# A change to a kernel

A Trainium2 kernel in Tile for eight cores. Each change is traced through the code before it is run; then its result is given, and at the end why.

## The inputs

From the reference program:

~~~python
kernel_name = 'mk_vit_tower_d1_tok_img1024_r4_e47d9e'
~~~

The reference program's inputs, by name, type and shape, before any split over the cores:

~~~text
x: bfloat16 [64, 3, 96, 96]
L0_tok_cls_token: bfloat16 [1, 1, 256]
L0_tok_cls_pos_embedding: bfloat16 [1, 1, 256]
L0_tok_ln1_g: bfloat16 [768]
L0_tok_ln1_b: bfloat16 [768]
L0_tok_W: bfloat16 [768, 256]
L0_tok_bias: bfloat16 [256]
L0_tok_ln2_g: bfloat16 [256]
L0_tok_ln2_b: bfloat16 [256]
L0_attn_Wqkv: bfloat16 [256, 768]
L0_attn_bqkv: bfloat16 [768]
L0_attn_Wout: bfloat16 [256, 256]
L0_attn_bout: bfloat16 [256]
L0_ffn_W1: bfloat16 [1024, 256]
L0_ffn_b1: bfloat16 [1024]
L0_ffn_W2: bfloat16 [256, 1024]
L0_ffn_b2: bfloat16 [256]
~~~

## The kernel

This version passes the check below. Parts that the changes do not touch are left out, as marked.

~~~python
from contextlib import ExitStack
import numpy as np
import ml_dtypes
import concourse.bass as bass
import concourse.tile as tile
from concourse import mybir
from concourse.libnrt import PhysicalAddress
from concourse.replica_groups import get_dma_mask_from_physical
ACT = mybir.ActivationFunctionType
ALU = mybir.AluOpType
AX = mybir.AxisListType
F32 = mybir.dt.float32
BF = mybir.dt.bfloat16
EPS = 1e-5
MAGIC = 12582912.0
B, NT, D, NH = 8, 37, 256, 16
TOK = B * NT
TILES = [(0, 111), (111, 111), (222, 74)]
PAD = 27
def input_shard_spec():
    return {"x": (("core_a", "core_b", "hbm"), None, None, None)}
def _tables():
# ... lines 23 to 27 left out
    pe = np.concatenate([np.sin(xv), np.cos(xv), np.sin(yv), np.cos(yv)], axis=1)
    pe37 = np.concatenate([np.zeros((1, 256)), pe], axis=0)
    inv = 1.0 / (f32(10000.0) ** (np.arange(0, 16, 2, dtype=f32) / f32(16)))
    fr = np.arange(37, dtype=f32)[:, None] * inv[None]
    emb = np.concatenate([fr, fr], axis=1)
# ... lines 33 to 38 left out
    nsel = -(p[:, None] == 1).astype(f32)
    cf = np.concatenate([cosT, sinT, hm, pe111, nsel], axis=1).astype(f32)
# ... lines 41 to 46 left out
    cb = np.concatenate([np.eye(128), rows, cosT, sinT], axis=1).astype(ml_dtypes.bfloat16)
    return cf, cb
def _phys_on_chip(arm, rank):
    want = arm.logical - arm.logical % 8 + rank
    base = arm.pa.phys - arm.pa.phys % 8
    for k in range(8):
        pa = PhysicalAddress.from_phys(base + k, arm.pa.node_id)
        if pa.to_logical() == want:
            return pa
    raise AssertionError
def kernel(tc, ins, outs):
    nc = tc.nc
    pe, ve, act, gp, sp = nc.tensor, nc.vector, nc.scalar, nc.gpsimd, nc.sync
    cf_np, cb_np = _tables()
    cf_d = nc.inline_tensor(cf_np, name="cf_table")
    cb_d = nc.inline_tensor(cb_np, name="cb_table")
    x, out = ins["x"], outs[0]
    A = lambda n: ins[n]
    out_rows = out[:, :, :].rearrange("b n d -> (b n) d")
    with (
        tc.sbuf_pool(name="sb", bufs=1) as sb,
        tc.psum_pool(name="pm", bufs=2) as pm,
        tc.psum_pool(name="pw", bufs=1) as pw,
        ExitStack() as phase,
    ):
        act.preload_act_table_set("natural_log_exp_and_others")
        def S(shape, dt, name):
            return sb.tile(shape, dt, name=name)
        def P(shape, dt=F32):
            return pm.tile(shape, dt, name="mm")
# ... lines 77 to 82 stand in the diff
        g1 = S([128, 2, 3], BF, "g1")
        bl1 = S([128, 2, 3], BF, "bl1")
        cb = S([128, cb_np.shape[1]], BF, "cb")
        cf = S([128, cf_np.shape[1]], F32, "cf")
        xv = x.rearrange("b c (t r) w -> c b t (r w)", r=8)
        onesb = S([128, 512], BF, "onesb")
        ve.memset(onesb[:], 1.0)
        sp.dma_start(out=Wt[:].rearrange("p t c d -> p t (c d)"), in_=A("L0_tok_W").rearrange("(t p c) d -> p t (c d)", p=128, c=3))
        act.dma_start(out=cb[:], in_=cb_d[:, :])
        sp.dma_start(out=X[:, 0, :], in_=xv[0])
        act.dma_start(out=X[:, 1, :], in_=xv[1])
# ... lines 94 to 121 stand in the diff
        cosH, sinH = cb[:, 350:387], cb[:, 387:424]
        cosT, sinT, hm = cf[:, 0:37], cf[:, 37:74], cf[:, 74:82]
        peT = cf[0:111, 82:338]
        nsel = cf[0:2, 338:339]
        ones1 = onesb[0:1, 0:128]
        ones2 = onesb[0:2, 0:111]
        onesc = onesb[:, 0:1]
        epsc = S([128, 1], F32, "epsc")
        ve.memset(epsc[:], EPS)
        XP = TOK + 37
        xT = S([128, 6, XP], BF, "xT")
        xsq = S([128, 6, XP], BF, "xsq")
        ve.memset(xT[:].rearrange("p k (b n) -> p k b n", n=NT)[:, :, :, 0:1], 0.0)
        for t_ in (xT, xsq):
            ve.memset(t_[:, :, TOK:], 0.0)
        aT = S([128, 2, TOK + PAD], BF, "aT")
        qT = S([128, 2, TOK + PAD], BF, "qT")
        kT = S([128, 2, TOK + PAD], BF, "kT")
        for t_ in (aT, qT, kT):
            ve.memset(t_[:, :, TOK:], 0.0)
        km = S([128, 2, 8, TOK + PAD], BF, "km")
# ... lines 143 to 207 stand in the diff
                for j in range(6):
                    pe.matmul(stp[:, k_, i : i + 1], lhsT=t_[:, j, 111 * i : 111 * i + 111], rhs=onesc, start=(j == 0), stop=(j == 5))
        sums = S([111, 3], F32, "sums")
        ve.tensor_copy(out=sums[:], in_=stp[:, 0, :])
        musq = S([111, 3], F32, "musq")
# ... lines 213 to 301 stand in the diff
            Wf = (W1, W2)[w][:].rearrange("p a b -> p (a b)")
            k_ = slice(1024 * half, 1024 * half + 1024)
            ta, tb = TA[w]
            ve.tensor_scalar(out=ta[:], in0=Wf[:, k_], scalar1=TH[w][:, 0:1], scalar2=None, op0=ALU.is_gt)
            ve.tensor_scalar(out=tb[:], in0=Wf[:, k_], scalar1=TH[w][:, 1:2], scalar2=None, op0=ALU.is_lt)
            ve.tensor_tensor(out=TB[w][:, k_], in0=ta[:], in1=tb[:], op=ALU.subtract)
        T1T = S([128, 2, 1024], BF, "T1T")
        T2T = S([128, 8, 256], BF, "T2T")
        t1v = TB[0][:].rearrange("p (a b) -> p a b", a=8)
        t2v = TB[1][:].rearrange("p (a b) -> p a b", a=2)
        def turn1(a0, c):
            ps = P([128, 4, 128], BF)
            for a_ in range(4):
                pe.transpose(ps[:, a_, :], t1v[:, a0 + a_, 128 * c : 128 * c + 128], ident)
            act.copy(T1T[:, c, 128 * a0 : 128 * a0 + 512], ps[:].rearrange("p a b -> p (a b)"))
        def turn2(a_, k0):
            ps = P([128, 4, 128], BF)
# ... lines 319 to 327 stand in the diff
        def qk_mm(which, c):
            col = 256 * which + 128 * c
            r_ = []
            for Wm in (Wqkv, Wrot):
                t_ = pE.tile([128, 512], F32, name="z")[:, 0:TOK]
                for kk in range(2):
                    pe.matmul(t_, lhsT=Wm[:, kk, col : col + 128], rhs=aT[:, kk, 0:TOK], start=(kk == 0), stop=(kk == 1))
                r_.append(t_)
            return r_
        qk = {(w, c): qk_mm(w, c) for w, c in ((1, 0), (1, 1), (0, 0))}
        for c in range(2):
            j = 2 + c
            pq, pr = qk[1, c]
            t1, t2 = S([128, TOK], BF, f"t1{j}"), S([128, TOK], BF, f"t2{j}")
            ve.scalar_tensor_tensor(out=v_(t1[:]), in0=v_(pq), scalar=bqc[:, j : j + 1], in1=cosB, op0=ALU.add, op1=ALU.mult)
            ve.scalar_tensor_tensor(out=v_(t2[:]), in0=v_(pr), scalar=brc[:, j : j + 1], in1=sinB, op0=ALU.add, op1=ALU.mult)
            ve.tensor_tensor(out=kT[:, c, 0:TOK], in0=t1[:], in1=t2[:], op=ALU.add)
        qk[0, 1] = qk_mm(0, 1)
        QB = {}
        for c in range(2):
            for k, (src, bias) in enumerate(zip(qk[0, c], (bqc, brc))):
                QB[c, k] = S([128, TOK], BF, f"qb{c}{k}")
                act.activation(out=QB[c, k][:], in_=src, func=ACT.Identity, bias=bias[:, c : c + 1])
        for v in range(8):
            o_, i_, s_ = km[:, :, v, 0:TOK], kT[:, :, 0:TOK], hm[:, v : v + 1]
            if v in (1, 3, 5):
                act.activation(out=o_, in_=i_, func=ACT.Copy, scale=s_)
            elif v == 7:
                gp.tensor_scalar(out=o_, in0=i_, scalar1=s_, scalar2=1.0, op0=ALU.mult, op1=ALU.mult)
            else:
                ve.tensor_scalar(out=o_, in0=i_, scalar1=s_, scalar2=None, op0=ALU.mult)
        for c in range(2):
            t1, t2 = S([128, TOK], BF, f"t1{c}"), S([128, TOK], BF, f"t2{c}")
# ... lines 361 to 377 stand in the diff
        pA = phase.enter_context(tc.psum_pool(name="pA", bufs=1, reuse_waits="tile"))
        atT = S([128, 2, TOK], BF, "atT")
        NMT, AT, AN = {}, {}, {}
        def score(g):
            for c in range(2):
                Sp = pS.tile([128, 512], F32, name="Sp")
                for i in range(2):
                    b = 2 * g + i
                    pe.matmul(Sp[64 * i : 64 * i + 64, 0:296], lhsT=qT[:, c, NT * b : NT * b + 64], rhs=km[:, c, :, NT * b : NT * b + 37], start=True, stop=True)
                ve.tensor_reduce(out=NM[g][:, 8 * c : 8 * c + 8], in_=Sp[:, 0:296].rearrange("p (h n) -> p h n", n=NT), axis=AX.X, op=ALU.max, negate=True)
        def turn_max(g):
            ps = PW([128, 128], BF)
            pe.transpose(ps[:], NM[g][:], ident)
            NMT[g] = S([128, 128], BF, f"nmT{g}")
            act.copy(NMT[g][:], ps[:])
        def scoreT(g, i):
            b = 2 * g + i
            st = pT.tile([128, 8, NT], F32, name="st")
            for c in range(2):
                for v in range(8):
                    pe.matmul(st[64 * c : 64 * c + 64, v, :], lhsT=sel[:, 8 * c + v, :], rhs=NMT[g][:, 64 * i : 64 * i + 37], start=True, stop=False)
                    pe.matmul(st[64 * c : 64 * c + 37, v, :], lhsT=km[:, c, v, NT * b : NT * b + 37], rhs=qT[:, c, NT * b : NT * b + 37], start=False, stop=True)
            act.activation(out=PT[:, b, 0:296], in_=st[:].rearrange("p h n -> p (h n)"), func=ACT.Exp, scale=0.25)
        def pv(g):
            at = pA.tile([128, 8, 34], F32, name="at")
            for i in range(2):
                b = 2 * g + i
                for v in range(8):
                    pe.matmul(at[64 * i : 64 * i + 64, v, :], lhsT=PT[:, b, NT * v : NT * v + 64], rhs=Vb[:, b, v, :], start=True, stop=True)
            AT[g] = at
        def norm(g):
            atv = AT[g][:].rearrange("p v (c e) -> p c v e", e=17)
            rc = S([128, 2, 8], F32, f"rc{g}")
            ve.reciprocal(out=rc[:].unsqueeze(3), in_=atv[:, :, :, 16:17])
            an = S([128, 2, 8, 16], BF, f"an{g}")
            ve.tensor_tensor(out=an[:], in0=atv[:, :, :, 0:16], in1=rc[:].unsqueeze(3).to_broadcast([128, 2, 8, 16]), op=ALU.mult)
            AN[g] = an
        def turn_out(g):
            ps = PW([128, 2, 128], BF)
            for c in range(2):
                pe.transpose(ps[:, c, :], AN[g][:, c].rearrange("p v e -> p (v e)"), ident)
            act.copy(
# ... lines 420 to 553 stand in the diff
                root = _phys_on_chip(arm, 0)
                if r == 0:
                    cc.wait_entry_barrier(synchronizes=[])
                    total = sum(bin(get_dma_mask_from_physical(_phys_on_chip(arm, s).phys, root.phys)).count("1") for s in range(1, 8))
                    for i in range(3):
                        cc.wait_inc(cc.sems[i], total, acquire=[land[i][:]])
                else:
                    for i in range(3):
                        cc.remote_dma(
                            land[i][:, r - 1, :], O[i][:], remote_sem=cc.sems[i], pid=root.pnc, routing_id=root.rid,
                            dma_engine_mask=get_dma_mask_from_physical(arm.pa.phys, root.phys),
                        )
        for i, (t0, n) in enumerate(TILES):
            dst = out_rows[TOK:, :].rearrange("(r m) d -> m r d", m=TOK)[t0 : t0 + n]
            sp.dma_start(out=dst, in_=land[i][:])
~~~

## The check

Each version is built for the chip and then run in the instruction-level simulator with its race detector on. The run must end, and the outputs must be finite and agree with the reference within bounds. A version can fail by a data race, a semaphore race, a deadlock, NaN or inf, wrong values, a read of memory that it has not written, or a refusal by the build. The simulator fills memory that was never written with NaN and refuses most reads of bytes that still belong to an earlier tile. Tile gives a tile its slot at its first write; tiles of one tag take their slots in the order in which the code first writes them, while other ready work may be reordered; a deadlock over slots is found when the kernel is built.

## Change 1, to the kernel above

~~~diff
--- before.py
+++ after.py
@@ -77,6 +77,9 @@
         def PW(shape, dt=F32):
             return pw.tile(shape, dt, name="pw")
         pE = phase.enter_context(tc.psum_pool(name="pE", bufs=5))
+        ET = mybir.EngineType
+        man = ExitStack()
+        man.enter_context(tc.manual_schedule(engines={ET.PE, ET.DVE, ET.Activation, ET.Pool}))
         X = S([96, 3, 768], BF, "X")
         Xr = S([96, 3, 6, 128], BF, "Xr")
         Wt = S([128, 2, 3, 256], BF, "Wt")
@@ -94,28 +97,30 @@
         sp.dma_start(out=X[:, 2, :], in_=xv[2])
         gp.dma_start(out=g1[:], in_=A("L0_tok_ln1_g").rearrange("(t p c) -> p t c", p=128, c=3))
         gp.dma_start(out=bl1[:], in_=A("L0_tok_ln1_b").rearrange("(t p c) -> p t c", p=128, c=3))
-        vecs = {}
-        for n in ("L0_tok_bias", "L0_tok_ln2_g", "L0_attn_bout", "L0_ffn_b2"):
-            vecs[n] = S([1, 256], BF, "v" + n)
-            gp.dma_start(out=vecs[n][:], in_=A(n).rearrange("(o d) -> o d", o=1))
         v3 = S([3, 256], BF, "v3")
+        vecs = {n: S([1, 256], BF, "v" + n) for n in ("L0_tok_bias", "L0_tok_ln2_g", "L0_attn_bout", "L0_ffn_b2")}
+        bq6 = S([6, 128], BF, "bq6")
+        b1r = S([2, 1024], BF, "b1r")
+        Wqkv = S([128, 2, 768], BF, "Wqkv")
+        Wout = S([128, 2, 256], BF, "Wout")
+        W1 = S([128, 8, 256], BF, "W1")
+        W2 = S([128, 2, 1024], BF, "W2")
+        row = lambda n: A(n).rearrange("(o d) -> o d", o=1)
+        act.dma_start(out=vecs["L0_tok_bias"][:], in_=row("L0_tok_bias"))
+        sp.dma_start(out=vecs["L0_tok_ln2_g"][:], in_=row("L0_tok_ln2_g"))
         gp.dma_start(out=v3[0:1, :], in_=A("L0_tok_cls_token").rearrange("a o d -> (a o) d"))
         gp.dma_start(out=v3[1:2, :], in_=A("L0_tok_cls_pos_embedding").rearrange("a o d -> (a o) d"))
-        gp.dma_start(out=v3[2:3, :], in_=A("L0_tok_ln2_b").rearrange("(o d) -> o d", o=1))
-        bq6 = S([6, 128], BF, "bq6")
+        gp.dma_start(out=v3[2:3, :], in_=row("L0_tok_ln2_b"))
         gp.dma_start(out=bq6[:], in_=A("L0_attn_bqkv").rearrange("(o d) -> o d", d=128))
-        b1r = S([2, 1024], BF, "b1r")
+        act.dma_start(out=cf[:], in_=cf_d[:, :])
+        sp.dma_start(out=Wqkv[:], in_=A("L0_attn_Wqkv").rearrange("(c p) d -> p c d", p=128))
+        sp.dma_start(out=Wout[:], in_=A("L0_attn_Wout").rearrange("(c p) d -> p c d", p=128))
+        gp.dma_start(out=vecs["L0_attn_bout"][:], in_=row("L0_attn_bout"))
+        gp.dma_start(out=vecs["L0_ffn_b2"][:], in_=row("L0_ffn_b2"))
+        sp.dma_start(out=W1[:], in_=A("L0_ffn_W1").rearrange("(c p) d -> p c d", p=128))
+        sp.dma_start(out=W2[:], in_=A("L0_ffn_W2").rearrange("(c p) d -> p c d", p=128))
         for o_ in range(2):
-            act.dma_start(out=b1r[o_ : o_ + 1, :], in_=A("L0_ffn_b1").rearrange("(o d) -> o d", o=1))
-        act.dma_start(out=cf[:], in_=cf_d[:, :])
-        Wqkv = S([128, 2, 768], BF, "Wqkv")
-        sp.dma_start(out=Wqkv[:], in_=A("L0_attn_Wqkv").rearrange("(c p) d -> p c d", p=128))
-        Wout = S([128, 2, 256], BF, "Wout")
-        sp.dma_start(out=Wout[:], in_=A("L0_attn_Wout").rearrange("(c p) d -> p c d", p=128))
-        W1 = S([128, 8, 256], BF, "W1")
-        sp.dma_start(out=W1[:], in_=A("L0_ffn_W1").rearrange("(c p) d -> p c d", p=128))
-        W2 = S([128, 2, 1024], BF, "W2")
-        sp.dma_start(out=W2[:], in_=A("L0_ffn_W2").rearrange("(c p) d -> p c d", p=128))
+            sp.dma_start(out=b1r[o_ : o_ + 1, :], in_=row("L0_ffn_b1"))
         ident = cb[:, 0:128]
         sel3 = cb[0:3, 128:239]
         selp = cb[0:1, 239:350]
@@ -143,65 +148,69 @@
         ve.memset(km[:, :, :, TOK:], 0.0)
         onesF = S([128, 128], F32, "onesF")
         ve.memset(onesF[:], 1.0)
-        NM = []
-        for g in range(4):
-            nm = S([128, 128], BF, f"nm{g}")
+        NM = [S([128, 128], BF, f"nm{g}") for g in range(4)]
+        for nm in NM:
             ve.memset(nm[:], 0.0)
-            NM.append(nm)
+        F16 = mybir.dt.float16
+        m1536 = S([128, 1], F32, "m1536")
+        ve.memset(m1536[:], -1536.0)
         Wrot = S([128, 2, 512], BF, "Wrot")
         wv_ = Wqkv[:, :, 0:512].rearrange("p c (h d two) -> p c h d two", d=8, two=2)
         wr_ = Wrot[:].rearrange("p c (h two d) -> p c h two d", d=8, two=2)
+        br4 = S([4, 128], BF, "br4")
+        b4 = bq6[0:4, :].rearrange("p (h d two) -> p h d two", d=8, two=2)
+        r4 = br4[:].rearrange("p (h two d) -> p h two d", d=8, two=2)
+        sel = S([128, 16, 64], BF, "sel")
+        Vb = S([128, B, 8, 34], BF, "Vb")
+        PT = S([128, B, 8 * NT + PAD], BF, "PT")
+        ident16 = S([128, 128], F16, "ident16")
+        gp.memset(sel[:], 0.0)
+        gp.tensor_copy(out=sel[:, :, 0:NT], in_=ident[:, 0:16].unsqueeze(2).to_broadcast([128, 16, NT]))
+        gp.tensor_scalar(out=r4[:, :, 0, :], in0=b4[:, :, :, 1], scalar1=-1.0, scalar2=1.0, op0=ALU.mult, op1=ALU.mult)
+        gp.tensor_copy(out=r4[:, :, 1, :], in_=b4[:, :, :, 0])
         for c in range(2):
             gp.tensor_scalar(out=wr_[:, c, :, 0, :], in0=wv_[:, c, :, :, 1], scalar1=-1.0, scalar2=1.0, op0=ALU.mult, op1=ALU.mult)
             gp.tensor_copy(out=wr_[:, c, :, 1, :], in_=wv_[:, c, :, :, 0])
-        br4 = S([4, 128], BF, "br4")
-        b4 = bq6[0:4, :].rearrange("p (h d two) -> p h d two", d=8, two=2)
-        r4 = br4[:].rearrange("p (h two d) -> p h two d", d=8, two=2)
-        gp.tensor_scalar(out=r4[:, :, 0, :], in0=b4[:, :, :, 1], scalar1=-1.0, scalar2=1.0, op0=ALU.mult, op1=ALU.mult)
-        gp.tensor_copy(out=r4[:, :, 1, :], in_=b4[:, :, :, 0])
-        sel = S([128, 16, 64], BF, "sel")
-        gp.memset(sel[:], 0.0)
-        gp.tensor_copy(out=sel[:, :, 0:NT], in_=ident[:, 0:16].unsqueeze(2).to_broadcast([128, 16, NT]))
-        Vb = S([128, B, 8, 34], BF, "Vb")
         gp.memset(Vb[:], 0.0)
         for hh in range(2):
             gp.memset(Vb[64 * hh : 64 * hh + 37, :, :, 17 * hh + 16 : 17 * hh + 17], 1.0)
-        PT = S([128, B, 8 * NT + PAD], BF, "PT")
         gp.memset(PT[:, :, 8 * NT :], 1.0)
-        F16 = mybir.dt.float16
-        ident16 = S([128, 128], F16, "ident16")
         gp.tensor_copy(out=ident16[:], in_=ident)
-        m1536 = S([128, 1], F32, "m1536")
-        ve.memset(m1536[:], -1536.0)
-        mhalf = S([111, 1], F32, "mhalf")
-        ve.memset(mhalf[:], -0.5)
-        def warm(k):
-            w_ = pE.tile([128, 512], F32, name="z")
+        land = [S([n, 7, 256], BF, f"land{i}") for i, (t0, n) in enumerate(TILES)]
+        for l in land:
+            gp.memset(l[:], 0.0)
+        def warm(w_, k):
             for _ in range(k):
                 pe.matmul(w_[:], lhsT=onesb[:, 0:128], rhs=onesb[:], start=True, stop=True)
-        warm(7)
+        warm(pE.tile([128, 512], F32, name="z"), 6)
         csp = PW([128, 256])
         for j in range(6):
             pe.matmul(csp[:], lhsT=g1[:, j % 2, j // 2 : j // 2 + 1].to_broadcast([128, 128]), rhs=Wt[:, j % 2, j // 2, :], start=(j == 0), stop=(j == 5))
         gU, gW = S([128, 6, 256], BF, "gU"), S([128, 6, 256], BF, "gW")
-        for j in range(6):
-            ve.tensor_scalar(out=gU[:, j, :], in0=Wt[:, j % 2, j // 2, :], scalar1=g1[:, j % 2, j // 2 : j // 2 + 1], scalar2=None, op0=ALU.mult)
         CSn = S([128, 256], BF, "CSn")
         act.activation(out=CSn[:], in_=csp[:], func=ACT.Copy, scale=-1.0 / 768.0)
+        for c, js in enumerate(((0, 1, 2), (3, 4), (5,))):
+            for j in js:
+                ve.tensor_scalar(out=gU[:, j, :], in0=Wt[:, j % 2, j // 2, :], scalar1=g1[:, j % 2, j // 2 : j // 2 + 1], scalar2=None, op0=ALU.mult)
+            ve.tensor_copy(out=Xr[:, c].rearrange("p w (r e) -> p w r e", r=8), in_=X[:, c, :].rearrange("p (r w e) -> p w r e", r=8, w=6))
+        zps = []
         for c in range(3):
-            ve.tensor_copy(out=Xr[:, c].rearrange("p w (r e) -> p w r e", r=8), in_=X[:, c, :].rearrange("p (r w e) -> p w r e", r=8, w=6))
-            ps = P([128, 6, 96], BF)
+            ps = pE.tile([128, 6, 96], BF, name="z") if c == 2 else P([128, 6, 96], BF)
             for w in range(6):
                 pe.transpose(ps[:, w, :], Xr[:, c, w], ident[0:96, 0:96])
             src = ps[:].rearrange("p w (b h t) -> p t b h w", b=8, h=6)
-            for t in range(2):
-                dst = xT[:, 2 * c + t, 0:TOK].rearrange("p (b n) -> p b n", n=NT)[:, :, 1:].rearrange("p b (h w) -> p b h w", h=6)
-                if t:
-                    ve.tensor_copy(out=dst, in_=src[:, t])
-                else:
-                    act.copy(dst, src[:, t])
+            dst = [xT[:, 2 * c + t, 0:TOK].rearrange("p (b n) -> p b n", n=NT)[:, :, 1:].rearrange("p b (h w) -> p b h w", h=6) for t in range(2)]
+            act.copy(dst[0], src[:, 0])
             ve.tensor_tensor(out=gW[:, 2 * c : 2 * c + 2, :], in0=gU[:, 2 * c : 2 * c + 2, :], in1=CSn[:].unsqueeze(1).to_broadcast([128, 2, 256]), op=ALU.add)
-            ve.tensor_tensor(out=xsq[:, 2 * c : 2 * c + 2, 0:TOK], in0=xT[:, 2 * c : 2 * c + 2, 0:TOK], in1=xT[:, 2 * c : 2 * c + 2, 0:TOK], op=ALU.mult)
+            ve.tensor_copy(out=dst[1], in_=src[:, 1])
+        for c in range(3):
+            act.activation(out=xsq[:, 2 * c, 0:TOK], in_=xT[:, 2 * c, 0:TOK], func=ACT.Square)
+            ve.tensor_tensor(out=xsq[:, 2 * c + 1, 0:TOK], in0=xT[:, 2 * c + 1, 0:TOK], in1=xT[:, 2 * c + 1, 0:TOK], op=ALU.mult)
+        zps = [pE.tile([128, 512], F32, name="z") for _ in range(3)]
+        for c in range(3):
+            for i, (t0, n) in enumerate(TILES):
+                for j in (2 * c, 2 * c + 1):
+                    pe.matmul(zps[i][0:n, 0:256], lhsT=xT[:, j, t0 : t0 + n], rhs=gW[:, j, :], start=(j == 0), stop=(j == 5))
         stp = P([111, 2, 3])
         for k_, t_ in enumerate((xT, xsq)):
             for i in range(3):
@@ -213,89 +222,129 @@
         ve.scalar_tensor_tensor(out=musq[:], in0=sums[:], scalar=1.0 / 768.0**2, in1=sums[:], op0=ALU.mult, op1=ALU.mult)
         var1 = S([111, 3], F32, "var1")
         ve.scalar_tensor_tensor(out=var1[:], in0=stp[:, 1, :], scalar=1.0 / 768.0, in1=musq[:], op0=ALU.mult, op1=ALU.subtract)
-        lnv = S([111, 3], F32, "lnv")
-        act.activation(out=lnv[:], in_=var1[:], func=ACT.Ln, bias=epsc[0:111, :])
-        sd = S([111, 3], F32, "sd")
-        act.activation(out=sd[:], in_=lnv[:], func=ACT.Exp, scale=0.5)
-        e2 = S([111, 3], F32, "e2")
-        ve.tensor_scalar(out=e2[:], in0=var1[:], scalar1=EPS, scalar2=EPS * EPS, op0=ALU.mult, op1=ALU.add)
         bw = PW([128, 256])
         for j in range(6):
             pe.matmul(bw[:], lhsT=bl1[:, j % 2, j // 2 : j // 2 + 1].to_broadcast([128, 128]), rhs=Wt[:, j % 2, j // 2, :], start=(j == 0), stop=False)
         pe.matmul(bw[:], lhsT=ones1, rhs=vecs["L0_tok_bias"][:], start=False, stop=True)
         bW = S([128, 256], F32, "bW")
         act.copy(bW[:], bw[:])
-        g2p = PW([111, 256])
+        lnv = S([111, 3], F32, "lnv")
+        act.activation(out=lnv[:], in_=var1[:], func=ACT.Ln, bias=epsc[0:111, :])
+        sd = S([111, 3], F32, "sd")
+        act.activation(out=sd[:], in_=lnv[:], func=ACT.Exp, scale=0.5)
+        g2p = P([111, 256])
         pe.matmul(g2p[:], lhsT=selp, rhs=vecs["L0_tok_ln2_g"][:], start=True, stop=True)
         G2 = S([111, 256], F32, "G2")
         act.copy(G2[:], g2p[:])
         adp = PW([111, 256])
         pe.matmul(adp[:], lhsT=sel3, rhs=v3[:], start=True, stop=True)
         ADD = S([111, 256], F32, "ADD")
-        ve.tensor_tensor(out=ADD[:], in0=adp[:], in1=peT, op=ALU.add)
+        e2 = S([111, 3], F32, "e2")
         bqc, brc = S([128, 6], F32, "bqc"), S([128, 4], F32, "brc")
-        for src, dst, n in ((bq6, bqc, 6), (br4, brc, 4)):
-            ps = PW([128, 8], BF)
-            pe.transpose(ps[:, 0:n], src[:], ident[0:n, 0:n])
-            ve.tensor_copy(out=dst[:], in_=ps[:, 0:n])
-        def rsqrt(out_, var, bias, n, w, tag, sc=-0.5):
-            l = S([128, w], F32, "ln" + tag)
+        bvb = S([128, 2], BF, "bvb")
+        BO, B2 = S([111, 256], F32, "BO"), S([111, 256], F32, "B2")
+        def rsqrt(out_, var, bias, n, tag):
+            l = S([128, 1], F32, "ln" + tag)
             act.activation(out=l[0:n, :], in_=var, func=ACT.Ln, bias=bias)
-            act.activation(out=out_, in_=l[0:n, :], func=ACT.Exp, scale=sc)
+            act.activation(out=out_, in_=l[0:n, :], func=ACT.Exp, scale=-0.5)
         def stats(src, n, tag):
             st = S([128, 6], F32, "st" + tag)
             ve.bn_stats(out=st[0:n, :], in_=src)
             mv = S([128, 2], F32, "mv" + tag)
             ve.bn_aggr(out=mv[0:n, :], in_=st[0:n, :])
             return mv
-        HB = []
-        for i, (t0, n) in enumerate(TILES):
-            zp = pE.tile([128, 512], F32, name="z")
-            for j in range(6):
-                pe.matmul(zp[0:n, 0:256], lhsT=xT[:, j, t0 : t0 + n], rhs=gW[:, j, :], start=(j == 0), stop=(j == 5))
-            zs = S([111, 256], F32, f"zs{i}")
-            ve.scalar_tensor_tensor(out=zs[0:n, :], in0=bW[0:n, :], scalar=sd[0:n, i : i + 1], in1=zp[0:n, 0:256], op0=ALU.mult, op1=ALU.add)
-            mv = stats(zs[0:n, :], n, f"b{i}")
-            r2 = S([111, 1], F32, f"r2{i}")
-            rsqrt(r2[0:n, :], mv[0:n, 1:2], e2[0:n, i : i + 1], n, 1, f"b{i}")
-            u = S([111, 256], F32, f"u{i}")
-            ve.scalar_tensor_tensor(out=u[0:n, :], in0=zs[0:n, :], scalar=mv[0:n, 0:1], in1=G2[0:n, :], op0=ALU.subtract, op1=ALU.mult)
-            h = S([111, 256], F32, f"h{i}")
-            ve.scalar_tensor_tensor(out=h[0:n, :], in0=u[0:n, :], scalar=r2[0:n, :], in1=ADD[0:n, :], op0=ALU.mult, op1=ALU.add)
-            HB.append(h)
-            mv = stats(h[0:n, :], n, f"c{i}")
-            r3 = S([111, 1], F32, f"r3{i}")
-            rsqrt(r3[0:n, :], mv[0:n, 1:2], epsc[0:n, :], n, 1, f"c{i}")
-            a = S([111, 256], BF, f"a{i}")
-            ve.tensor_scalar(out=a[0:n, :], in0=h[0:n, :], scalar1=mv[0:n, 0:1], scalar2=r3[0:n, :], op0=ALU.subtract, op1=ALU.mult)
+        TN = [n for _, n in TILES]
+        tl = lambda w, dt, nm: [S([111, w], dt, f"{nm}{i}") for i in range(3)]
+        ZS, U, H, AA, R2, R3, HB = tl(256, F32, "zs"), tl(256, F32, "u"), tl(256, F32, "h"), tl(256, BF, "a"), tl(1, F32, "r2"), tl(1, F32, "r3"), tl(256, F32, "hb")
+        MV2, MV3 = {}, {}
+        def f_zs(i):
+            n = TN[i]
+            ve.scalar_tensor_tensor(out=ZS[i][0:n, :], in0=bW[0:n, :], scalar=sd[0:n, i : i + 1], in1=zps[i][0:n, 0:256], op0=ALU.mult, op1=ALU.add)
+        def f_s2(i):
+            n = TN[i]
+            MV2[i] = stats(ZS[i][0:n, :], n, f"b{i}")
+            rsqrt(R2[i][0:n, :], MV2[i][0:n, 1:2], e2[0:n, i : i + 1], n, f"b{i}")
+        def f_u(i):
+            n = TN[i]
+            ve.scalar_tensor_tensor(out=U[i][0:n, :], in0=ZS[i][0:n, :], scalar=MV2[i][0:n, 0:1], in1=G2[0:n, :], op0=ALU.subtract, op1=ALU.mult)
+        def f_h(i):
+            n = TN[i]
+            ve.scalar_tensor_tensor(out=H[i][0:n, :], in0=U[i][0:n, :], scalar=R2[i][0:n, :], in1=ADD[0:n, :], op0=ALU.mult, op1=ALU.add)
+        def f_hb(i):
+            n = TN[i]
+            gp.tensor_tensor(out=HB[i][0:n, :], in0=H[i][0:n, :], in1=BO[0:n, :], op=ALU.add)
+        def f_s3(i):
+            n = TN[i]
+            MV3[i] = stats(H[i][0:n, :], n, f"c{i}")
+            rsqrt(R3[i][0:n, :], MV3[i][0:n, 1:2], epsc[0:n, :], n, f"c{i}")
+        def f_a(i):
+            t0, n = TILES[i]
+            ve.tensor_scalar(out=AA[i][0:n, :], in0=H[i][0:n, :], scalar1=MV3[i][0:n, 0:1], scalar2=R3[i][0:n, :], op0=ALU.subtract, op1=ALU.mult)
+        def f_t(i):
+            t0, n = TILES[i]
             ps = P([128, 2, 112], BF)
             for c in range(2):
-                pe.transpose(ps[:, c, 0:n], a[0:n, 128 * c : 128 * c + 128], ident[0:n, 0:n])
+                pe.transpose(ps[:, c, 0:n], AA[i][0:n, 128 * c : 128 * c + 128], ident[0:n, 0:n])
             act.copy(aT[:, :, t0 : t0 + n], ps[:, :, 0:n])
-        WS, TH = [], []
-        for tag, W in (("1", W1), ("2", W2)):
-            Wf = W[:].rearrange("p a b -> p (a b)")
-            junk = S([128, 2048], BF, "junk" + tag)
-            ab = S([128, 4], F32, "ab" + tag)
-            tp = PW([128, 1])
-            for k in range(4):
-                act.activation(out=junk[:, 512 * k : 512 * k + 512], in_=Wf[:, 512 * k : 512 * k + 512], func=ACT.Abs, accum_out=ab[:, k : k + 1])
-                pe.matmul(tp[:], lhsT=onesF[:], rhs=ab[:, k : k + 1], start=(k == 0), stop=(k == 3))
-            ws = S([128, 1], F32, "ws" + tag)
-            ve.tensor_scalar(out=ws[:], in0=tp[:], scalar1=1.0 / 262144.0, scalar2=EPS, op0=ALU.mult, op1=ALU.max)
-            th = S([128, 2], F32, "th" + tag)
-            ve.tensor_scalar(out=th[:, 0:1], in0=ws[:], scalar1=0.5, scalar2=None, op0=ALU.mult)
-            ve.tensor_scalar(out=th[:, 1:2], in0=ws[:], scalar1=-0.5, scalar2=None, op0=ALU.mult)
-            WS.append(ws)
-            TH.append(th)
+        AB = [S([128, 4], F32, f"ab{w}") for w in range(2)]
+        WS, TH = [S([128, 1], F32, f"ws{w}") for w in range(2)], [S([128, 2], F32, f"th{w}") for w in range(2)]
+        junk = S([128, 2048], BF, "junk")
+        def w_abs(w, k):
+            Wf = (W1, W2)[w][:].rearrange("p a b -> p (a b)")[:, 512 * k : 512 * k + 512]
+            act.activation(out=junk[:, 512 * k : 512 * k + 512], in_=Wf, func=ACT.Abs, accum_out=AB[w][:, k : k + 1])
+        def w_thr(w):
+            tp = PW([128, 4])
+            pe.matmul(tp[:], lhsT=onesF[:], rhs=AB[w][:], start=True, stop=True)
+            sm = S([128, 1], F32, f"sm{w}")
+            ve.tensor_reduce(out=sm[:], in_=tp[:], axis=AX.X, op=ALU.add)
+            ve.tensor_scalar(out=WS[w][:], in0=sm[:], scalar1=1.0 / 262144.0, scalar2=EPS, op0=ALU.mult, op1=ALU.max)
+            ve.tensor_scalar(out=TH[w][:, 0:1], in0=WS[w][:], scalar1=0.5, scalar2=None, op0=ALU.mult)
+            ve.tensor_scalar(out=TH[w][:, 1:2], in0=WS[w][:], scalar1=-0.5, scalar2=None, op0=ALU.mult)
         ws1, ws2 = WS
-        rws = S([2, 1], F32, "rws")
-        ve.reciprocal(out=rws[:], in_=ws1[0:2, :])
-        b1f, b1h, b1t, b1p = S([2, 1024], F32, "b1f"), S([2, 1024], BF, "b1h"), S([2, 1024], F32, "b1t"), S([2, 1024], BF, "b1p")
-        gp.tensor_scalar(out=b1f[:], in0=b1r[:], scalar1=rws[:], scalar2=1.0, op0=ALU.mult, op1=ALU.mult)
-        gp.tensor_copy(out=b1h[:], in_=b1f[:])
-        gp.tensor_tensor(out=b1t[:], in0=b1h[:], in1=nsel.to_broadcast([2, 1024]), op=ALU.mult)
-        gp.tensor_tensor(out=b1p[:], in0=b1f[:], in1=b1t[:], op=ALU.add)
+        f_zs(0)
+        f_zs(1)
+        ve.tensor_scalar(out=e2[:], in0=var1[:], scalar1=EPS, scalar2=EPS * EPS, op0=ALU.mult, op1=ALU.add)
+        f_s2(0)
+        f_s2(1)
+        f_u(0)
+        f_zs(2)
+        ve.tensor_tensor(out=ADD[:], in0=adp[:], in1=peT, op=ALU.add)
+        w_abs(0, 0)
+        for src, dst, n in ((bq6, bqc, 6), (br4, brc, 4)):
+            ps = PW([128, 8], BF)
+            pe.transpose(ps[:, 0:n], src[:], ident[0:n, 0:n])
+            ve.tensor_copy(out=dst[:], in_=ps[:, 0:n])
+        ve.tensor_copy(out=bvb[:], in_=bqc[:, 4:6])
+        bop = PW([111, 256])
+        for c in range(2):
+            pe.matmul(bop[:], lhsT=bvb[:, c : c + 1].to_broadcast([128, 111]), rhs=Wout[:, c, :], start=(c == 0), stop=False)
+        pe.matmul(bop[:], lhsT=ones1[:, 0:111], rhs=vecs["L0_attn_bout"][:], start=False, stop=True)
+        f_h(0)
+        f_u(1)
+        f_s2(2)
+        act.copy(BO[:], bop[:])
+        f_s3(0)
+        f_h(1)
+        b2p = PW([111, 256])
+        pe.matmul(b2p[:], lhsT=ones1[:, 0:111], rhs=vecs["L0_ffn_b2"][:], start=True, stop=True)
+        act.copy(B2[:], b2p[:])
+        f_u(2)
+        f_s3(1)
+        wz = pE.tile([128, 512], F32, name="z")
+        warm(wz, 16)
+        f_a(0)
+        f_t(0)
+        w_abs(0, 1)
+        f_h(2)
+        f_a(1)
+        f_s3(2)
+        warm(wz, 4)
+        f_t(1)
+        f_a(2)
+        warm(wz, 4)
+        f_t(2)
+        for i in range(3):
+            f_hb(i)
         TB = [S([128, 2048], BF, "T" + tag) for tag in "12"]
         TA = [[S([128, 1024], BF, f"t{q_}{tag}") for q_ in "ab"] for tag in "12"]
         def compare(w, half):
@@ -319,9 +368,6 @@
             for k in range(4):
                 pe.transpose(ps[:, k, :], t2v[:, a_, 128 * (k0 + k) : 128 * (k0 + k) + 128], ident)
             act.copy(T2T[:, k0 : k0 + 4, 128 * a_ : 128 * a_ + 128], ps[:])
-        man = ExitStack()
-        ET = mybir.EngineType
-        man.enter_context(tc.manual_schedule(engines={ET.PE, ET.DVE, ET.Activation}))
         cosB, sinB = (t_.unsqueeze(1).to_broadcast([128, B, NT]) for t_ in (cosT, sinT))
         cosHB, sinHB = (t_.unsqueeze(1).to_broadcast([128, B, NT]) for t_ in (cosH, sinH))
         v_ = lambda T: T.rearrange("p (b n) -> p b n", n=NT)
@@ -361,17 +407,19 @@
             ve.tensor_tensor(out=v_(t1[:]), in0=v_(QB[c, 0][:]), in1=cosHB, op=ALU.mult)
             ve.tensor_tensor(out=v_(t2[:]), in0=v_(QB[c, 1][:]), in1=sinHB, op=ALU.mult)
             ve.tensor_tensor(out=qT[:, c, 0:TOK], in0=t1[:], in1=t2[:], op=ALU.add)
-        for b0 in (0, 4):
+        def v_mm(b0):
             vp = P([128, 4, 128])
             for b in range(b0, b0 + 4):
                 for hh in range(2):
                     for kk in range(2):
                         pe.matmul(vp[64 * hh : 64 * hh + 37, b - b0, :], lhsT=aT[:, kk, NT * b : NT * b + 37], rhs=Wqkv[:, kk, 512 + 128 * hh : 640 + 128 * hh], start=(kk == 0), stop=(kk == 1))
-            for hh in range(2):
-                act.copy(
-                    Vb[64 * hh : 64 * hh + 37, b0 : b0 + 4, :, 17 * hh : 17 * hh + 16],
-                    vp[64 * hh : 64 * hh + 37].rearrange("p b (h d) -> p b h d", d=16),
-                )
+            return vp
+        def v_copy(vp, b0, hh):
+            act.copy(
+                Vb[64 * hh : 64 * hh + 37, b0 : b0 + 4, :, 17 * hh : 17 * hh + 16],
+                vp[64 * hh : 64 * hh + 37].rearrange("p b (h d) -> p b h d", d=16),
+            )
+        vps = [v_mm(0), v_mm(4)]
         phase.close()
         pS = phase.enter_context(tc.psum_pool(name="pS", bufs=2, reuse_waits="tile"))
         pT = phase.enter_context(tc.psum_pool(name="pT", bufs=2, reuse_waits="tile"))
@@ -420,134 +468,222 @@
                 atT[:, :, 74 * g : 74 * g + 74].rearrange("p c (i n) -> p c i n", n=NT),
                 ps[:].rearrange("p c (i n) -> p c i n", i=2)[:, :, :, 0:37],
             )
+        xqT = S([128, 2, TOK], BF, "xqT")
+        H2, H2B, XN, XR, XQ, AM, R4 = tl(256, F32, "h2_"), tl(256, F32, "h2b"), tl(256, F32, "xn"), tl(256, F32, "xr"), tl(256, BF, "xq"), tl(4, F32, "am"), tl(1, F32, "r4")
+        OP, MV4 = {}, {}
+        def proj(i):
+            t0, n = TILES[i]
+            op = (PW if i == 2 else P)([111, 256])
+            for c in range(2):
+                pe.matmul(op[0:n, :], lhsT=atT[:, c, t0 : t0 + n], rhs=Wout[:, c, :], start=(c == 0), stop=(c == 1))
+            OP[i] = op
+        def a_h(i):
+            n = TN[i]
+            ve.tensor_tensor(out=H2[i][0:n, :], in0=OP[i][0:n, :], in1=HB[i][0:n, :], op=ALU.add)
+            gp.tensor_tensor(out=H2B[i][0:n, :], in0=H2[i][0:n, :], in1=B2[0:n, :], op=ALU.add)
+        def a_s(i):
+            n = TN[i]
+            MV4[i] = stats(H2[i][0:n, :], n, f"d{i}")
+            rsqrt(R4[i][0:n, :], MV4[i][0:n, 1:2], epsc[0:n, :], n, f"d{i}")
+        def a_n(i):
+            n = TN[i]
+            am, xn = AM[i], XN[i]
+            ve.tensor_scalar(out=xn[0:n, :], in0=H2[i][0:n, :], scalar1=MV4[i][0:n, 0:1], scalar2=R4[i][0:n, :], op0=ALU.subtract, op1=ALU.mult)
+            ve.tensor_reduce(out=am[0:n, 0:1], in_=xn[0:n, :], axis=AX.X, op=ALU.max, apply_absolute_value=True)
+        def a_m(i):
+            n = TN[i]
+            am = AM[i]
+            ve.tensor_scalar(out=am[0:n, 1:2], in0=am[0:n, 0:1], scalar1=EPS, scalar2=1.0 / 127.0, op0=ALU.max, op1=ALU.mult)
+        def a_r(i):
+            n = TN[i]
+            ve.reciprocal(out=AM[i][0:n, 2:3], in_=AM[i][0:n, 1:2])
+        def a_q1(i):
+            n = TN[i]
+            ve.tensor_scalar(out=XR[i][0:n, :], in0=XN[i][0:n, :], scalar1=AM[i][0:n, 2:3], scalar2=MAGIC, op0=ALU.mult, op1=ALU.add)
+        def a_q2(i):
+            n = TN[i]
+            ve.tensor_scalar(out=XQ[i][0:n, :], in0=XR[i][0:n, :], scalar1=MAGIC, scalar2=AM[i][0:n, 1:2], op0=ALU.subtract, op1=ALU.mult)
         score(0)
         score(1)
         turn_max(0)
+        turn_max(1)
+        w_abs(0, 2)
         scoreT(0, 0)
+        w_abs(0, 3)
         scoreT(0, 1)
-        turn_max(1)
+        for hh in range(2):
+            v_copy(vps[0], 0, hh)
         score(2)
+        w_thr(0)
+        rws = S([2, 1], F32, "rws")
+        ve.reciprocal(out=rws[:], in_=ws1[0:2, :])
+        b1f, b1h, b1t, b1p = S([2, 1024], F32, "b1f"), S([2, 1024], BF, "b1h"), S([2, 1024], F32, "b1t"), S([2, 1024], BF, "b1p")
+        gp.tensor_scalar(out=b1f[:], in0=b1r[:], scalar1=rws[:], scalar2=1.0, op0=ALU.mult, op1=ALU.mult)
+        gp.tensor_copy(out=b1h[:], in_=b1f[:])
+        gp.tensor_tensor(out=b1t[:], in0=b1h[:], in1=nsel.to_broadcast([2, 1024]), op=ALU.mult)
+        gp.tensor_tensor(out=b1p[:], in0=b1f[:], in1=b1t[:], op=ALU.add)
         compare(0, 0)
         scoreT(1, 0)
         pv(0)
+        turn_max(2)
+        scoreT(1, 1)
+        for hh in range(2):
+            v_copy(vps[1], 4, hh)
         norm(0)
-        scoreT(1, 1)
-        turn_max(2)
         score(3)
+        compare(0, 1)
+        w_abs(1, 0)
+        w_abs(1, 1)
+        turn_out(0)
+        pv(1)
+        turn_max(3)
+        norm(1)
+        scoreT(2, 0)
+        w_abs(1, 2)
         turn1(0, 0)
         turn1(0, 1)
-        pv(1)
-        norm(1)
-        compare(0, 1)
-        turn_out(0)
-        scoreT(2, 0)
         scoreT(2, 1)
-        turn_max(3)
+        w_abs(1, 3)
+        turn_out(1)
+        proj(0)
+        w_thr(1)
+        pv(2)
+        a_h(0)
+        compare(1, 0)
+        scoreT(3, 0)
+        a_s(0)
         turn1(4, 0)
         turn1(4, 1)
-        compare(1, 0)
-        pv(2)
         norm(2)
-        turn_out(1)
-        scoreT(3, 0)
         scoreT(3, 1)
+        turn_out(2)
+        proj(1)
         compare(1, 1)
+        pv(3)
+        a_n(0)
+        a_h(1)
+        a_m(0)
+        norm(3)
+        a_s(1)
         turn2(0, 0)
         turn2(0, 4)
-        pv(3)
-        norm(3)
-        turn_out(2)
-        turn2(1, 0)
-        turn2(1, 4)
+        a_r(0)
         turn_out(3)
-        man.close()
-        bvb = S([128, 2], BF, "bvb")
-        ve.tensor_copy(out=bvb[:], in_=bqc[:, 4:6])
-        bop = PW([111, 256])
-        for c in range(2):
-            pe.matmul(bop[:], lhsT=bvb[:, c : c + 1].to_broadcast([128, 111]), rhs=Wout[:, c, :], start=(c == 0), stop=False)
-        pe.matmul(bop[:], lhsT=ones1[:, 0:111], rhs=vecs["L0_attn_bout"][:], start=False, stop=True)
-        BO = S([111, 256], F32, "BO")
-        act.copy(BO[:], bop[:])
-        b2p = PW([111, 256])
-        pe.matmul(b2p[:], lhsT=ones1[:, 0:111], rhs=vecs["L0_ffn_b2"][:], start=True, stop=True)
-        B2 = S([111, 256], F32, "B2")
-        act.copy(B2[:], b2p[:])
-        HBO = []
-        for i, (t0, n) in enumerate(TILES):
-            hb = S([111, 256], F32, f"hb{i}")
-            gp.tensor_tensor(out=hb[0:n, :], in0=HB[i][0:n, :], in1=BO[0:n, :], op=ALU.add)
-            HBO.append(hb)
-        OP = []
-        for i, (t0, n) in enumerate(TILES):
-            op = (PW if i == 2 else P)([111, 256])
-            for c in range(2):
-                pe.matmul(op[0:n, :], lhsT=atT[:, c, t0 : t0 + n], rhs=Wout[:, c, :], start=(c == 0), stop=(c == 1))
-            OP.append(op)
+        a_q1(0)
+        proj(2)
+        a_q2(0)
+        a_h(2)
+        a_n(1)
+        a_s(2)
+        a_m(1)
+        act.preload_act_table_set("gelu_and_others")
+        a_r(1)
         phase.close()
         pF = phase.enter_context(tc.psum_pool(name="pF", bufs=2, reuse_waits="tile"))
         pG = phase.enter_context(tc.psum_pool(name="pG", bufs=1, reuse_waits="tile"))
-        xqT = S([128, 2, TOK], BF, "xqT")
-        H2B = []
-        for i, (t0, n) in enumerate(TILES):
-            h2 = S([111, 256], F32, f"h2{i}")
-            ve.tensor_tensor(out=h2[0:n, :], in0=OP[i][0:n, :], in1=HBO[i][0:n, :], op=ALU.add)
-            h2b = S([111, 256], F32, f"h2b{i}")
-            gp.tensor_tensor(out=h2b[0:n, :], in0=h2[0:n, :], in1=B2[0:n, :], op=ALU.add)
-            H2B.append(h2b)
-            mv = stats(h2[0:n, :], n, f"d{i}")
-            r = S([111, 1], F32, f"r4{i}")
-            ve_ = S([111, 1], F32, f"ve{i}")
-            ve.tensor_scalar(out=ve_[0:n, :], in0=mv[0:n, 1:2], scalar1=EPS, scalar2=None, op0=ALU.add)
-            gp.tensor_tensor(out=r[0:n, :], in0=ve_[0:n, :], in1=mhalf[0:n, :], op=ALU.pow)
-            xn = S([111, 256], F32, f"xn{i}")
-            ve.tensor_scalar(out=xn[0:n, :], in0=h2[0:n, :], scalar1=mv[0:n, 0:1], scalar2=r[0:n, :], op0=ALU.subtract, op1=ALU.mult)
-            am = S([111, 4], F32, f"am{i}")
-            ve.tensor_reduce(out=am[0:n, 0:1], in_=xn[0:n, :], axis=AX.X, op=ALU.max, apply_absolute_value=True)
-            ve.tensor_scalar(out=am[0:n, 1:2], in0=am[0:n, 0:1], scalar1=EPS, scalar2=1.0 / 127.0, op0=ALU.max, op1=ALU.mult)
-            ve.reciprocal(out=am[0:n, 2:3], in_=am[0:n, 1:2])
-            xr = S([111, 256], F32, f"xr{i}")
-            ve.tensor_scalar(out=xr[0:n, :], in0=xn[0:n, :], scalar1=am[0:n, 2:3], scalar2=MAGIC, op0=ALU.mult, op1=ALU.add)
-            xq = S([111, 256], BF, f"xq{i}")
-            ve.tensor_scalar(out=xq[0:n, :], in0=xr[0:n, :], scalar1=MAGIC, scalar2=am[0:n, 1:2], op0=ALU.subtract, op1=ALU.mult)
+        def a_t(i):
+            t0, n = TILES[i]
             ps = pG.tile([128, 2, 112], BF, name="xt")
             for c in range(2):
-                pe.transpose(ps[:, c, 0:n], xq[0:n, 128 * c : 128 * c + 128], ident[0:n, 0:n])
+                pe.transpose(ps[:, c, 0:n], XQ[i][0:n, 128 * c : 128 * c + 128], ident[0:n, 0:n])
             act.copy(xqT[:, :, t0 : t0 + n], ps[:, :, 0:n])
-        land = [S([n, 7, 256], BF, f"land{i}") for i, (t0, n) in enumerate(TILES)]
-        for l in land:
-            gp.memset(l[:], 0.0)
-        O = []
-        for i, (t0, n) in enumerate(TILES):
-            g = S([111, 1024], BF, f"g{i}")
-            gs = S([111, 6], F32, f"gs{i}")
-            for k in range(2):
-                cols = slice(512 * k, 512 * k + 512)
-                ps = pF.tile([111, 512], F32, name="f1")
-                for c in range(2):
-                    pe.matmul(ps[0:n, :], lhsT=xqT[:, c, t0 : t0 + n], rhs=T1T[:, c, cols], start=(c == 0), stop=False)
-                pe.matmul(ps[0:n, :], lhsT=ones2[:, 0:n], rhs=b1p[:, cols], start=False, stop=True)
-                act.activation(out=g[0:n, cols], in_=ps[0:n, :], func=ACT.Gelu, scale=ws1[0:n, :])
-                ve.tensor_reduce(out=gs[0:n, k : k + 1], in_=g[0:n, cols], axis=AX.X, op=ALU.max, apply_absolute_value=True)
-            ve.tensor_scalar(out=gs[0:n, 2:3], in0=gs[0:n, 0:1], scalar1=gs[0:n, 1:2], scalar2=EPS, op0=ALU.max, op1=ALU.max)
-            ve.tensor_scalar(out=gs[0:n, 3:4], in0=gs[0:n, 2:3], scalar1=1.0 / 127.0, scalar2=None, op0=ALU.mult)
+        G, GS, GQ, GQT, GT, FP, O = tl(1024, BF, "g"), tl(6, F32, "gs"), tl(1024, F16, "gq"), [S([128, 8, 112], BF, f"gqT{i}") for i in range(3)], {}, {}, [S([n, 256], BF, f"o{i}") for i, (_, n) in enumerate(TILES)]
+        def b_f1(i, k):
+            t0, n = TILES[i]
+            cols = slice(512 * k, 512 * k + 512)
+            ps = pF.tile([111, 512], F32, name="f1")
+            pe.matmul(ps[0:n, :], lhsT=ones2[:, 0:n], rhs=b1p[:, cols], start=True, stop=False)
+            for c in range(2):
+                pe.matmul(ps[0:n, :], lhsT=xqT[:, c, t0 : t0 + n], rhs=T1T[:, c, cols], start=False, stop=(c == 1))
+            act.activation(out=G[i][0:n, cols], in_=ps[0:n, :], func=ACT.Gelu, scale=ws1[0:n, :])
+        def b_red(i, k):
+            n = TN[i]
+            gs = GS[i]
+            ve.tensor_reduce(out=gs[0:n, k : k + 1], in_=G[i][0:n, 512 * k : 512 * k + 512], axis=AX.X, op=ALU.max, apply_absolute_value=True)
+            if k == 0:
+                ve.tensor_scalar(out=gs[0:n, 2:3], in0=gs[0:n, 0:1], scalar1=EPS, scalar2=None, op0=ALU.max)
+        def b_s1(i):
+            n = TN[i]
+            gs = GS[i]
+            ve.tensor_scalar(out=gs[0:n, 3:4], in0=gs[0:n, 1:2], scalar1=gs[0:n, 2:3], scalar2=1.0 / 127.0, op0=ALU.max, op1=ALU.mult)
+        def b_s2(i):
+            n = TN[i]
+            gs = GS[i]
             ve.reciprocal(out=gs[0:n, 4:5], in_=gs[0:n, 3:4])
-            ve.tensor_scalar(out=gs[0:n, 5:6], in0=gs[0:n, 3:4], scalar1=ws2[0:n, :], scalar2=None, op0=ALU.mult)
-            gq = S([111, 1024], F16, f"gq{i}")
-            ve.tensor_scalar(out=gq[0:n, :], in0=g[0:n, :], scalar1=gs[0:n, 4:5], scalar2=1536.0, op0=ALU.mult, op1=ALU.add)
+        def b_q(i):
+            n = TN[i]
+            ve.tensor_scalar(out=GQ[i][0:n, :], in0=G[i][0:n, :], scalar1=GS[i][0:n, 4:5], scalar2=1536.0, op0=ALU.mult, op1=ALU.add)
+        def b_t(i):
+            n = TN[i]
             tp = pG.tile([128, 8, 112], F16, name="gt")
             for hc in range(8):
-                pe.transpose(tp[:, hc, 0:n], gq[0:n, 128 * hc : 128 * hc + 128], ident16[0:n, 0:n])
-            gqT = S([128, 8, 112], BF, f"gqT{i}")
-            act.activation(out=gqT[:, 0:4, 0:n], in_=tp[:, 0:4, 0:n], func=ACT.Identity, bias=m1536[:])
-            ve.tensor_scalar(out=gqT[:, 4:8, 0:n], in0=tp[:, 4:8, 0:n], scalar1=1536.0, scalar2=None, op0=ALU.subtract)
-            fp = pG.tile([111, 256], F32, name="fp")
+                pe.transpose(tp[:, hc, 0:n], GQ[i][0:n, 128 * hc : 128 * hc + 128], ident16[0:n, 0:n])
+            GT[i] = tp
+        def b_e(i):
+            n = TN[i]
+            act.activation(out=GQT[i][:, 0:4, 0:n], in_=GT[i][:, 0:4, 0:n], func=ACT.Identity, bias=m1536[:])
+            ve.tensor_scalar(out=GQT[i][:, 4:8, 0:n], in0=GT[i][:, 4:8, 0:n], scalar1=1536.0, scalar2=None, op0=ALU.subtract)
+        def b_s3(i):
+            n = TN[i]
+            ve.tensor_scalar(out=GS[i][0:n, 5:6], in0=GS[i][0:n, 3:4], scalar1=ws2[0:n, :], scalar2=None, op0=ALU.mult)
+        def b_f2(i):
+            n = TN[i]
+            FP[i] = pG.tile([111, 256], F32, name="fp")
             for hc in range(8):
-                pe.matmul(fp[0:n, :], lhsT=gqT[:, hc, 0:n], rhs=T2T[:, hc, :], start=(hc == 0), stop=(hc == 7))
-            o = S([n, 256], BF, f"o{i}")
-            ve.scalar_tensor_tensor(out=o[:], in0=fp[0:n, :], scalar=gs[0:n, 5:6], in1=H2B[i][0:n, :], op0=ALU.mult, op1=ALU.add)
-            O.append(o)
-            act.dma_start(out=out_rows[t0 : t0 + n, :], in_=o[:])
+                pe.matmul(FP[i][0:n, :], lhsT=GQT[i][:, hc, 0:n], rhs=T2T[:, hc, :], start=(hc == 0), stop=(hc == 7))
+        def b_o(i):
+            t0, n = TILES[i]
+            ve.scalar_tensor_tensor(out=O[i][:], in0=FP[i][0:n, :], scalar=GS[i][0:n, 5:6], in1=H2B[i][0:n, :], op0=ALU.mult, op1=ALU.add)
+            sp.dma_start(out=out_rows[t0 : t0 + n, :], in_=O[i][:])
+        a_t(0)
+        a_q1(1)
+        turn2(1, 0)
+        turn2(1, 4)
+        a_q2(1)
+        b_f1(0, 0)
+        a_n(2)
+        b_f1(0, 1)
+        a_m(2)
+        a_t(1)
+        a_r(2)
+        a_q1(2)
+        b_red(0, 0)
+        a_q2(2)
+        b_f1(1, 0)
+        b_red(0, 1)
+        b_f1(1, 1)
+        b_s1(0)
+        a_t(2)
+        b_s2(0)
+        b_red(1, 0)
+        b_q(0)
+        b_f1(2, 0)
+        b_red(1, 1)
+        b_t(0)
+        b_s1(1)
+        b_s3(0)
+        b_s2(1)
+        b_e(0)
+        b_f1(2, 1)
+        b_f2(0)
+        b_q(1)
+        b_red(2, 0)
+        b_t(1)
+        b_o(0)
+        b_e(1)
+        b_red(2, 1)
+        b_f2(1)
+        b_s1(2)
+        b_s3(1)
+        b_s2(2)
+        b_q(2)
+        b_t(2)
+        b_o(1)
+        b_s3(2)
+        b_e(2)
+        b_f2(2)
+        b_o(2)
+        man.close()
         with tc.collective(replica_groups=[list(range(8))], shared_outs=[l[:] for l in land], sems=3) as cc:
             for arm in tc.SwitchCoreId([mybir.EngineType.Pool], n=128):
                 r = arm.logical % 8
~~~

### Trace

1. Hunks in order.
   - Hunk 1: `manual_schedule` now opens at the top and adds Pool to PE, DVE and Activation.
   - Hunk 2: load DMAs move between the SP, Act and Pool queues; `bq6`, `b1r`, `W1`, `W2` are allocated earlier.
   - Hunk 3: Pool setup is reordered, `land` is cleared early, `mhalf` goes, the third `ps` uses tag "z", and `zps` holds three "z" tiles.
   - Hunk 4: the front part becomes `f_*`, `w_abs` and `w_thr`; `g2p` moves from "pw" to "mm"; `wz` is a new "z" tile.
   - Hunks 5 and 6: the old `man` goes; the V projection splits into `v_mm` and `v_copy`.
   - Hunk 7: projection and feed-forward become helpers, called together with the attention helpers in a new hand-written order; a gelu table preload is added; output DMAs go to SP.

2. PSUM banks. pm 2 + pw 1 + pE 5 = 8. After the first `phase.close()`: 3 + pS 2 + pT 2 + pA 1 = 8. After the second: 3 + pF 2 + pG with tags xt, gt, fp = 8. The largest new tiles are `[128, 6, 96]` BF (1152 bytes) and `gt` `[128, 8, 112]` F16 (1792 bytes). Each fits one 2 KiB bank.

3. Can a fixed order block on tag "z", with 5 slots? First writes: the warm tile, the third `ps`, `zps[0..2]`: five. `wz` is sixth and takes the warm tile's slot, which has only PE writes. The first `f_zs` reads precede it anyway. Then the `qk` line makes six tiles against five slots, and the sixth waits for `qk[1,0]`'s first tile. Its reader `ve.scalar_tensor_tensor(out=v_(t1[:]), in0=v_(pq)...` stands later in the text, but DVE reaches it needing only PE work from the first `qk_mm`. Ahead of it on DVE stand the setup work and the `f_*` work; what they need from PE comes earlier. No cycle there. `qk_mm(0, 1)` then waits on the other `kT` inputs' reads, likewise free to run.

4. Tag "mm", two slots. Order: `ps` c=0, `ps` c=1, `stp`, `g2p`, `f_t(0..2)`, two V tiles. `stp` follows both copies of c=0; `g2p` follows those of c=1. `f_t(0)` needs `stp` released, and `var1` reads it earlier. Both V tiles are then held at once. Is a third "mm" tile asked for before `v_copy`? Between them stand `score` (pS), `turn_max` and `w_thr` (pw), `scoreT` (pT) and `pv` (pA). The first is `turn1(0, 0)`, after all four `v_copy` calls. `proj(0)` holds one slot until `a_h(0)`, and `turn1(4, 0)` comes after `a_h(0)`. `proj(1)` is read by `a_h(1)` before `turn2(0, 0)`. It closes.

5. Tag "pw", one slot: it is safe if every reader stands ahead of the next writer. `csp` is read by `CSn`; `bw` by `bW`; `adp` by `ADD`, ahead of the two bias transposes; each of those by its `tensor_copy`; `bop` by `act.copy(BO[:], bop[:])` ahead of `b2p`. `turn_max`, `w_thr` and `turn_out` each contain their reader. `proj(2)` comes last, with `a_h(2)` reading it. No later "pw" tile exists.

6. pA has one slot: the calls run `pv(0)`, `norm(0)`, `pv(1)`, `norm(1)`, `pv(2)`, `norm(2)`, `pv(3)`, `norm(3)` with other work between. pG: `b_t(0)`, `b_e(0)`, `b_t(1)`, `b_e(1)`, `b_t(2)`, `b_e(2)`; and `b_f2(0)`, `b_o(0)`, `b_f2(1)`, `b_o(1)`, `b_f2(2)`. No tile is overwritten or waited for out of turn.

7. Does any helper read before its producer?
   - Front: `f_u(0)` follows `f_s2(0)`; `e2` precedes `f_s2(0)`; `f_h(0)` follows `ADD`; `f_s2(2)` follows `f_zs(2)`; `f_u(2)`, `f_h(2)`, `f_s3(2)`, `f_a(2)`, `f_t(2)` run in order. `f_hb` follows the `BO` copy and all three `H`.
   - Thresholds: `w_abs(0, 0..3)` all precede `w_thr(0)`, so the matmul on `AB[w]` sees four written columns; `w_abs(1, 0..3)` precede `w_thr(1)`. `compare(0, 0)` covers blocks 0 to 3 for `turn1(0, ·)`, `compare(0, 1)` blocks 4 to 7. `compare(1, 0)` and `(1, 1)` precede `turn2(0, ·)` and `turn2(1, ·)`.
   - `pv(0)` reads `Vb` for b = 0, 1 after `vps[0]` is copied; `pv(2)` reads b = 4, 5 after `vps[1]`.

8. `proj` ranges. `turn_out(g)` writes 74 columns from 74g. `proj(0)` reads 0 to 110 after `turn_out(1)`; `proj(1)` reads 111 to 221 after `turn_out(2)`; `proj(2)` reads 222 to 295 after `turn_out(3)`. The quantiser chain for tile 2 is `a_h`, `a_s`, `a_n`, `a_m`, `a_r`, `a_q1`, `a_q2`, `a_t`, and then `b_f1(2, 0)`. Each `b_f1(i, ·)` follows `a_t(i)`.

9. Gelu maxima. `b_red(i, 0)` writes columns 0 and 2, `b_red(i, 1)` column 1, and `b_s1` takes the larger of columns 1 and 2 divided by 127, as the old two-step form did. `b_red(2, 1)` follows `b_f1(2, 1)`. Column 5 is written by `b_s3(i)` before `b_o(i)` for i = 0, 1, 2. It closes.

10. Accumulation flags. `b_f1` now puts `start=True` on the bias matmul, which covers the same rows 0:n and 512 columns, and ends on c = 1. The three `zps` groups interleave; would one start clear another's bits? The Trainium skill's PSUM page limits that clearing to the bank containing the output, and each `zps` tile has its own bank. `w_thr` sums four columns after one matmul, giving the same total as four accumulated ones.

11. Are tile names shared? `tl(1024, BF, "g")` makes "g1", which is also the LayerNorm gain's name, so the two share one slot. The old code had `f"g{i}"` too. What matters is lifetime: the gain's last reads are `csp` and the `gU` scalings at the start, and `G[1]` is first written in `b_f1(1, 0)`. The slot is free by then. "h2_0", "h2b0", "hb0" and "h0" are distinct, as are "ab0", "ws0", "th0".

12. Activation tables. The gelu preload stands after `a_s(2)`, the last `Ln`/`Exp`; afterwards Act runs only copies, `Gelu` and `Identity`. The Trainium skill's ScalarE page says loads are normally placed before every activation needing one, so a misplaced preload would cost time only. Replacing `pow` by `Exp(-0.5·Ln(var + EPS))` gives error far below bf16 spacing; an occasional quantiser step may flip.

13. Operand rules. Pool's `f_hb` and `H2B` read SBUF only. `f_zs` and `ADD` take one PSUM input each. All SBUF pairs start at partition 0. `mhalf` has no use left. SBUF use does not grow: one `junk` replaces two, and most tiles only move.

14. `land` and the collective. The memsets move early and nothing else local writes `land` before the collective, which still lists it in `shared_outs`. An earlier clear only widens the gap to the remote writes. `O[i]` is a tile in the same shapes, read by an SP output DMA and by the remote DMA: two reads. Part of the collective code is left out and unchanged.

15. Weighing. No fault was met. The riskiest accesses are the held V tiles and the one-slot "pw" ring under a fixed order; `v_copy(vps[1], 4, hh)` before `turn1(0, 0)` and `act.copy(BO[:], bop[:])` before `b2p` close them. The remaining doubt is how the builder treats Pool under a manual schedule and quantiser flips. The forecast is a pass.

Verdict before the run: it passes the check (chance of passing: 82 in 100).

### Result

The version passed the check.

## Why change 1 passed

A near version read memory that it had not written, or went out of bounds:

~~~text
concourse.bass_interp.WorkerFailure: Worker process crashed during simulation: 6 (exit code 1)
Worker 6 raised RuntimeError: Attempt to read data for sbuf tensor land0_1350 (id: 193) accessed memory that's uninitialized
~~~

From that version to this one:

~~~diff
--- before.py
+++ after.py
@@ -177,4 +177,7 @@
         gp.memset(PT[:, :, 8 * NT :], 1.0)
         gp.tensor_copy(out=ident16[:], in_=ident)
+        land = [S([n, 7, 256], BF, f"land{i}") for i, (t0, n) in enumerate(TILES)]
+        for l in land:
+            gp.memset(l[:], 0.0)
         def warm(w_, k):
             for _ in range(k):
@@ -682,5 +685,4 @@
         b_o(2)
         man.close()
-        land = [S([n, 7, 256], BF, f"land{i}") for i, (t0, n) in enumerate(TILES)]
         with tc.collective(replica_groups=[list(range(8))], shared_outs=[l[:] for l in land], sems=3) as cc:
             for arm in tc.SwitchCoreId([mybir.EngineType.Pool], n=128):
~~~

On every core the last loop runs `sp.dma_start(out=dst, in_=land[i][:])`. The only remote writes to `land` come from `cc.remote_dma(land[i][:, r - 1, :], O[i][:], ... pid=root.pnc ...)`, and they land on the root. The wait for them, `cc.wait_inc(cc.sems[i], total, acquire=[land[i][:]])`, stands only in the `r == 0` arm. On the other seven cores `land` has just one printed writer, `gp.memset(l[:], 0.0)`. The change moves that line from just before the feed-forward loop to the end of the Pool setup near the start of the kernel, but keeps it.

The near version has no such memset; it only allocates `land` before the collective. Worker 6 then stopped on `sbuf tensor land0_1350`, "memory that's uninitialized". The message does not name the reader; by elimination it is the final SP output DMA of `land[0]`, the only local read of that tile in the kernel body, all of which is printed. The message speaks of worker 6 only.

The rule is from the check: unwritten memory must as a rule not be read. Here the memset supplies those bytes, and Tile orders it before the SP read. On the root, the memset stands before the collective that lists `land` in `shared_outs`, and the run reported no race with the incoming writes.

On a chip. No chip run of this version is shown, and a pass in the simulator leaves that open.

The trace in hindsight. Step 14 came nearest: it noted that "nothing else local writes `land` before the collective", but never asked who fills it on the seven non-root cores, whose final loop reads it. Step 15 named the V tiles and the "pw" ring as riskiest instead. Step 2 is false in "The largest new tiles are `[128, 6, 96]` BF (1152 bytes) and `gt`": the new `zps` and `wz` tiles, `[128, 512]` F32, take 2048 bytes, exactly one bank. The pass settles, for the simulator, the step 15 doubts about Pool under the manual schedule and quantiser flips. Step 11's shared slot for "g1" rests on reading the names as tags. Step 14 is false in "Part of the collective code is left out": all of it is printed, its first lines in the diff and the rest at the end of the kernel listing.

To carry over. When a change moves the clear of a buffer that only one core receives into, check that every other core that reads the buffer afterwards still has a writer for it.
